# A change to a kernel

A Trainium2 kernel in raw Bass. Each change is traced through the code before it is run; then its result is given, and at the end why.

## The inputs

From the reference program:

~~~python
kernel_name = 'mk_xattn_ffn_d2_seqx_r8_2d5807'
~~~

The reference program's inputs, by name, type and shape:

~~~text
x: float32 [32, 128, 128]
ctx_1024: float32 [32, 128, 128]
L0_xattn_Wq: float32 [128, 128]
L0_xattn_Wk: float32 [128, 128]
L0_xattn_Wv: float32 [128, 128]
L0_xattn_Wo: float32 [128, 128]
L0_ffn_Wg: float32 [128, 8]
L0_ffn_bg: float32 [8]
L0_ffn_W1: float32 [8, 128, 256]
L0_ffn_b1: float32 [8, 256]
L0_ffn_W2: float32 [8, 256, 128]
L0_ffn_b2: float32 [8, 128]
L1_xattn_q_w: float32 [128, 128]
L1_xattn_q_b: float32 [128]
L1_xattn_k_w: float32 [128, 128]
L1_xattn_k_b: float32 [128]
L1_xattn_v_w: float32 [128, 128]
L1_xattn_v_b: float32 [128]
L1_xattn_o_w: float32 [128, 128]
L1_xattn_o_b: float32 [128]
L1_ffn_W1: float32 [512, 128]
L1_ffn_b1: float32 [512]
L1_ffn_W2: float32 [128, 512]
L1_ffn_b2: float32 [128]
~~~

## The kernel

This version passes the check below. Parts that the changes do not touch are left out, as marked.

~~~python
from contextlib import ExitStack
import concourse.bass as bass
from concourse import mybir
F32 = mybir.dt.float32
BF16 = mybir.dt.bfloat16
U32 = mybir.dt.uint32
U16 = mybir.dt.uint16
ACT = mybir.ActivationFunctionType
ALU = mybir.AluOpType
AX = mybir.AxisListType
B, S, D = 32, 128, 128
H = 16
DH = D // H
E = 8
HID = 256
NCH = HID // 128
G = 4
NG = B // G
F = 512
FC = F // 128
WINDOW = 64
EPS = 1e-5
QB = 127.0
MAGIC = 1.5 * 2.0 ** 23
SLOT = 64
ROWS = 6 * DH
Q_L, K_L = 4, 3
# ... lines 28 to 66 left out
def build(nc, t, out):
    ctx = ExitStack()
    with ctx:
        def sb(name, shape, dt=F32):
            return ctx.enter_context(nc.sbuf_tensor(name, shape, dt))
        def ps(name, shape, dt=F32):
            return ctx.enter_context(nc.psum_tensor(name, shape, dt))
        def sem(name):
            return ctx.enter_context(nc.semaphore(name))
        X = sb("X", [128, B, D])
        ctxT = sb("ctxT", [128, B, S])
        ident = sb("ident", [128, 128])
        identb = sb("identb", [128, 128], BF16)
        rope_c = [sb(f"rope_c{i}", [128, 2, DH]) for i in range(2)]
        rope_s = [sb(f"rope_s{i}", [128, 2, DH]) for i in range(2)]
        pick = sb("pick", [128, H, 128], BF16)
        mask = sb("mask", [128, 2, 128], BF16)
        iota = sb("iota", [128, E])
        ones = sb("ones", [1, 128])
        wq = [sb(f"wq{i}", [128, D]) for i in range(2)]
        wkv = [sb(f"wkv{i}", [128, 2 * D]) for i in range(2)]
        wo = [sb(f"wo{i}", [128, D]) for i in range(2)]
        qkvb = sb("qkvb", [1, 3 * D])
        ob = sb("ob", [1, D])
        wg = sb("wg", [128, E])
        bg = sb("bg", [1, E])
        w1 = sb("w1", [128, E, HID])
        b1 = sb("b1", [128, E, NCH])
        w2 = sb("w2", [128, E, NCH, D])
        b2 = sb("b2", [E, D])
# ... lines 97 to 122 left out
        QT = [sb(f"QT{i}", [128, H // 2, 128], BF16) for i in range(2)]
        KT = [sb(f"KT{i}", [128, H // 2, 128], BF16) for i in range(2)]
        V = [sb(f"V{i}", [128, H, 32]) for i in range(4)]
# ... lines 126 to 128 left out
        PT = [sb(f"PT{i}", [128, H // 2, 128]) for i in range(2)]
# ... lines 130 to 132 left out
        onT = sb("onT", [128, 128])
        xg = sb("xg", [128, G, D])
        xgT = [sb(f"xgT{i}", [128, G, 128]) for i in range(2)]
        logit = sb("logit", [128, G, E])
        top = sb("top", [128, G, 8])
        topi = sb("topi", [128, G, 8], U32)
        topf = sb("topf", [128, G, 8])
# ... lines 140 to 148 left out
        combT = [sb(f"combT{i}", [E, G, 128]) for i in range(2)]
        hid = [[sb(f"hid{i}{c}", [128, G, 128]) for c in range(NCH)] for i in range(2)]
# ... lines 151 to 166 left out
        M = [ps(f"M{i}", [128, 512]) for i in range(4)]
        Mb = [m[:, :].bitcast(BF16) for m in M]
        loaded_first = sem("loaded_first")
        loaded_x = sem("loaded_x")
        loaded = sem("loaded")
        consts_pool = sem("consts_pool")
        wabs_ready = sem("wabs_ready")
        wsum_ps = sem("wsum_ps")
        wstep = sem("wstep")
        w_ternary = sem("w_ternary")
        out_done = [sem(f"out_done{i}") for i in range(2)]
        LOADS_FIRST, LOADS_X, LOADS = 16 * 9, 16 * 3, 16 * 20
        stats_ready = [sem(f"stats_ready{i}") for i in range(4)]
        ln_step = [sem(f"ln_step{i}") for i in range(4)]
        ln_ready = [sem(f"ln_ready{i}") for i in range(4)]
        LN_STEPS = 7
        CONSTS = 13
        WARM_UP = 16
        layers = [AttentionEvents(sem, L) for L in range(2)]
        m_xg = sem("m_xg")
        m_xgT_ps = sem("m_xgT_ps")
        m_xgT_sb = sem("m_xgT_sb")
        m_logit_ps = sem("m_logit_ps")
        m_logit_sb = sem("m_logit_sb")
        m_top = sem("m_top")
        m_carry = sem("m_carry")
# ... lines 193 to 201 left out
        m_y_added = sem("m_y_added")
        GATE_STEPS = 9
# ... lines 204 to 223 left out
        def after(eng, s, v):
            if not isinstance(v, int) or v > 0:
                eng.wait_ge(s, v)
        def one(tensor, n):
            return tensor[:, bass.ds(n, 1)].rearrange("p a b -> p (a b)")
        def pipeline(eng, L, step):
            FIRST, LAST, LOOP0, TURNS = -5, B, 3, (5, 6)[L]
            def peeled(n):
                step(n, n % 4, lambda k: 0 <= n + k < B)
            for n in range(FIRST, LOOP0):
                peeled(n)
            if eng is nc.tensor:
                keep_warm(layers[L])
            with eng.Fori(LOOP0, LOOP0 + 4 * (TURNS - 1) + 1, 4) as n:
                for i in range(4):
                    step(n + i, (LOOP0 + i) % 4, lambda k: True)
            for n in range(LOOP0 + 4 * TURNS, LAST + 1):
                peeled(n)
# ... lines 242 to 258 left out
        def _(sp):
            def load(counter, *pairs):
                for dst, src in pairs:
                    sp.dma_start(dst, src).then_inc(counter, 16)
            load(loaded_first, (X[:, 0:4, :], t["x"][:, 0:4, :]), (ident[:, :], t["c_ident"]),
                 (ctxT[:, 0:4, :], t["ctxT"][:, 0:4, :]), (wq[0][:, :], t["wq0"]), (wkv[0][:, :], t["wkv0"]),
                 (rope_c[0][:, :, :], t["c_rope_c0"]), (rope_s[0][:, :, :], t["c_rope_s0"]),
                 (identb[:, :].bitcast(U16), t["c_identb"]), (pick[:, :, :].bitcast(U16), t["c_pick"]))
            load(loaded_x, (X[:, 4:, :], t["x"][:, 4:, :]), (ctxT[:, 4:, :], t["ctxT"][:, 4:, :]),
                 (wo[0][:, :], t["wo0"]))
            load(loaded, (mask[:, 0, :].bitcast(U16), t["c_mask_qk"]), (mask[:, 1, :].bitcast(U16), t["c_mask_kq"]),
                 (rope_c[1][:, :, :], t["c_rope_c1"]), (rope_s[1][:, :, :], t["c_rope_s1"]),
                 (iota[:, :], t["c_iota"]), (wq[1][:, :], t["wq1"]), (wkv[1][:, :], t["wkv1"]),
                 (wo[1][:, :], t["wo1"]), (qkvb[:, :], t["qkvb"]), (ob[:, :], t["ob"]), (wg[:, :], t["wg"]),
                 (bg[:, :], t["bg"]), (w1[:, :, :], t["w1"]), (b1[:, :, :], t["b1"]), (w2[:, :, :, :], t["w2"]),
                 (b2[:, :], t["b2"]), (fw1[:, :], t["fw1"]), (fw2[:, :, :], t["fw2"]),
                 (fb1[:, :], t["fb1"].broadcast_to([128, F])), (fb2[:, :], t["fb2"].broadcast_to([128, D])))
            with sp.Fori(0, B - 1, 2) as n:
                for p in range(2):
                    sp.wait_ge(f_out, n + (p + 1))
                    sp.dma_start(out[:, bass.ds(n + p, 1), :].rearrange("p a b -> p (a b)"),
                                 yout[p][:, :]).then_inc(out_done[p], 16)
            for p in range(2):
                sp.wait_ge(out_done[p], 16 * (B // 2))
        @block.gpsimd
        def _(pool):
            pool.memset(minus_half[:, :], -0.5).then_inc(consts_pool, 1)
            pool.memset(half[:, :], 0.5).then_inc(consts_pool, 1)
            for i in range(2):
                pool.memset(stack[i][:, :, :], 0.0).then_inc(consts_pool, 1)
            for i in range(4):
                pool.memset(V[i][:, :, :], 1.0).then_inc(consts_pool, 1)
            pool.memset(msplit[:, :], 0.0).then_inc(consts_pool, 1)
            pool.memset(ones[:, :], 1.0).then_inc(consts_pool, 1)
            pool.memset(onesq[:, :], 1.0).then_inc(consts_pool, 1)
            pool.memset(absmax[:, :, :], 1.0).then_inc(consts_pool, 1)
            pool.memset(magic[:, :], MAGIC).then_inc(consts_pool, 1)
            pool.wait_ge(consts_pool, CONSTS)
            pool.wait_ge(loaded, LOADS)
            def moments(k, j):
                base = j * LN_STEPS
                at = bass.ds(j * 2, 2)
                pool.wait_ge(stats_ready[k], j * 2 + 2)
                after(pool, ln_ready[k], j * 2)
                if k > 1 and isinstance(j, int) and j == 0:
                    pool.wait_ge(ln_ready[k - 2], B)
                ln_m, ln_d, ln_q, ln_d2, ln_q2, ln_d3, ln_v = ln_tmp[k % 2]
                pool.tensor_tensor(ln_m[:, :], stats[:, at, 1], stats[:, at, 4], ALU.add).then_inc(ln_step[k], 1)
                pool.tensor_tensor(ln_d[:, :], stats[:, at, 1], stats[:, at, 4], ALU.subtract).then_inc(ln_step[k], 1)
                pool.tensor_tensor(ln_q[:, :], stats[:, at, 2], stats[:, at, 5], ALU.add).then_inc(ln_step[k], 1)
                pool.wait_ge(ln_step[k], base + 3)
                pool.tensor_tensor(mean[:, at], ln_m[:, :], half[:, 0:2], ALU.mult).then_inc(ln_ready[k], 1)
                pool.tensor_scalar(ln_d2[:, :], ln_d[:, :], 0.5, None, ALU.mult).then_inc(ln_step[k], 1)
                pool.tensor_scalar(ln_q2[:, :], ln_q[:, :], 1.0 / D, EPS, ALU.mult, ALU.add).then_inc(ln_step[k], 1)
                pool.wait_ge(ln_step[k], base + 5)
                pool.tensor_tensor(ln_d3[:, :], ln_d2[:, :], ln_d2[:, :], ALU.mult).then_inc(ln_step[k], 1)
                pool.wait_ge(ln_step[k], base + 6)
                pool.tensor_tensor(ln_v[:, :], ln_d3[:, :], ln_q2[:, :], ALU.add).then_inc(ln_step[k], 1)
                pool.wait_ge(ln_step[k], base + 7)
                pool.tensor_tensor(rstd[:, at], ln_v[:, :], minus_half[:, 0:2], ALU.pow).then_inc(ln_ready[k], 1)
            def context(a, n, p):
                after(pool, a.proj_ps, n - 1)
                pool.tensor_copy(ctx_now[p][:, :], one(ctxT, n)).then_inc(a.ctx_ready, 1)
            def contexts(a, n):
                context(a, n, 0)
                context(a, n + 1, 1)
            a = layers[0]
            pool.wait_ge(loaded_first, LOADS_FIRST)
            contexts(a, 0)
            moments(0, 0)
            moments(0, 1)
            contexts(a, 2)
            pool.wait_ge(loaded_x, LOADS_X)
            moments(0, 2)
            contexts(a, 4)
            moments(0, 3)
            contexts(a, 6)
            moments(0, 4)
            moments(1, 0)
            with pool.Fori(1, B // 2 - 4) as j:
                moments(0, j + 4)
                contexts(a, j * 2 + 6)
                moments(1, j)
# ... lines 342 to 368 left out
        def _(pe):
            def turn_xn(a, k, p):
                pe.wait_ge(a.xn_ready, k + 1)
                after(pe, a.v_copied, k)
                pe.transpose(M[0][:, 0:128], xn[p % 2][:, :], ident[:, :]).then_inc(a.xnT_ps, 1)
            def project(a, L, k, p):
                pe.wait_ge(a.ctx_ready, k + 1)
                pe.wait_ge(a.xnT_sb, k + 1)
                if L == 1:
                    pe.matmul(M[0][:, 128:512], ones[0:1, :], qkvb[0:1, :], start=True, stop=False,
                              skip_group_check=True)
                pe.matmul(M[0][:, 128:256], xnT[p % 2][:, :], wq[L][:, :], start=(L == 0), stop=True,
                          skip_group_check=True)
                pe.matmul(M[0][:, 256:512], ctx_now[p % 2][:, :], wkv[L][:, :], start=(L == 0), stop=True,
                          skip_group_check=True).then_inc(a.proj_ps, 1)
            def turn_q(a, k, p):
                pe.wait_ge(a.l_ready, k + 1)
                after(pe, a.kT_sb, k)
                for j in range(H // 2):
                    mm = pe.transpose(Mb[1][:, j * 128:(j + 1) * 128],
                                      stack[p % 2][:, 2 * j:2 * j + 2, :].rearrange("p a b -> p (a b)"),
                                      identb[:, :])
                mm.then_inc(a.qT_ps, 1)
            def turn_k(a, k, p):
                pe.wait_ge(a.qT_sb, k + 1)
# ... lines 394 to 416 left out
            def turn_max(a, k):
                pe.wait_ge(a.ms_ready, k + 1)
                after(pe, a.oT_sb, k)
                pe.transpose(Mb[2][:, 0:128], msplit[:, :], identb[:, :]).then_inc(a.mT_ps, 1)
            def scores_turned(a, L, k, p, u):
                pe.wait_ge((a.max0, a.max1)[u], k + 1)
                if u == 0:
                    pe.wait_ge(a.mT_sb, k + 1)
                masked(L, 1, pairs[u])
                for i in range(4):
                    for b in range(2):
                        r, j = 64 * b, 4 * u + i
                        pe.matmul(pairs[u][:, b, i, :], KT[p % 2][r:r + ROWS, j, :], QT[p % 2][r:r + ROWS, j, :],
                                  start=(L == 0), stop=False, skip_group_check=True)
                        mm = pe.matmul(pairs[u][:, b, i, :], pick[r:r + 64, 2 * j + b, :], mT[r:r + 64, :],
                                       start=False, stop=True, skip_group_check=True)
                mm.then_inc((a.st0_ps, a.st1_ps)[u], 1)
            def weighted(a, k, p, u):
# ... lines 435 to 444 left out
                if u == 1:
                    mm.then_inc(a.pv1, 1)
            def turn_o(a, k):
                pe.wait_ge(a.oT_sb, k + 1)
                after(pe, a.x_done, k)
                for j in range(4):
                    mm = pe.transpose(M[3][:, j * 128:(j + 1) * 128], oT[:, j, :], ident[:, :])
                mm.then_inc(a.o_ps, 1)
            def turn_on(a, k):
                pe.wait_ge(a.on_ready, k + 1)
                pe.transpose(M[3][:, 0:128], on[:, :], ident[:, :]).then_inc(a.onT_ps, 1)
            def project_out(a, L, k):
                pe.wait_ge(a.onT_sb, k + 1)
                if L == 1:
                    pe.matmul(M[3][:, 128:256], ones[0:1, :], ob[0:1, :], start=True, stop=False,
                              skip_group_check=True)
                pe.matmul(M[3][:, 128:256], onT[:, :], wo[L][:, :], start=(L == 0), stop=True,
                          skip_group_check=True).then_inc(a.y_ps, 1)
            def attention(L):
                a = layers[L]
                def step(n, p, there):
                    if there(0):
                        scores_turned(a, L, n, p, 0)
                        scores_turned(a, L, n, p, 1)
                    if there(2):
                        turn_q(a, n + 2, p + 2)
                    if there(1):
                        scores(a, L, n + 1, p + 1, 0)
                    if there(4):
                        turn_xn(a, n + 4, p + 4)
                    if there(-1):
                        turn_on(a, n - 1)
                    if there(0):
                        weighted(a, n, p, 0)
                    if there(1):
                        scores(a, L, n + 1, p + 1, 1)
                    if there(0):
                        weighted(a, n, p, 1)
                    if there(2):
                        turn_k(a, n + 2, p + 2)
                    if there(-1):
                        project_out(a, L, n - 1)
                    if there(4):
                        project(a, L, n + 4, p + 4)
                    if there(1):
                        turn_max(a, n + 1)
                    if there(0):
                        turn_o(a, n)
                if L == 0:
                    pe.wait_ge(loaded_x, LOADS_X)
                pipeline(pe, L, step)
            def moe_front(g, p):
                pe.wait_ge(m_xg, (g + 1) * G)
                after(pe, m_xgT_sb, g)
                for b in range(G):
                    mm = pe.transpose(M[0][:, b * 128:(b + 1) * 128], xg[:, b, :], ident[:, :])
                mm.then_inc(m_xgT_ps, 1)
                pe.wait_ge(m_xgT_sb, g + 1)
                after(pe, m_combT_sb, g)
                for b in range(G):
                    pe.matmul(M[1][:, b * E:(b + 1) * E], ones[0:1, :], bg[0:1, :], start=True, stop=False,
                              skip_group_check=True)
                    mm = pe.matmul(M[1][:, b * E:(b + 1) * E], xgT[p][:, b, :], wg[:, :], start=False, stop=True,
                                   skip_group_check=True)
                mm.then_inc(m_logit_ps, 1)
            def moe_comb(g, p):
                pe.wait_ge(m_comb, g + 1)
                for b in range(G):
                    mm = pe.transpose(M[1][0:E, b * 128:(b + 1) * 128], comb[p][:, b, :], ident[:, :])
                mm.then_inc(m_combT_ps, 1)
            def moe_hidden(g, p, e):
                for c in range(NCH):
                    k = e * NCH + c
                    bank = pairs[e % 2][:, c, :, :]
                    after(pe, m_h_sb, g * (E * NCH) + (k - 2 * NCH + 1))
                    pe.matmul(bank, w1[:, e, c * 128:(c + 1) * 128], xgT[p][:, :, :], start=True,
                              stop=True).then_inc(m_h_ps, 1)
            def moe_out(g, e):
                j = e + 1
                after(pe, m_y_added, g * ((E + 1) * G) + (j - 1) * G)
                pe.wait_ge(m_h_sb, g * (E * NCH) + (e + 1) * NCH)
                for b in range(G):
                    for c in range(NCH):
                        mm = pe.matmul(M[2 + j % 2][:, b * 128:(b + 1) * 128], hid[e % 2][c][:, b, :],
                                       w2[:, e, c, :], start=(c == 0), stop=(c == NCH - 1), skip_group_check=True)
                mm.then_inc(m_y_ps, 1)
            def moe_bias(g, p):
                pe.wait_ge(m_combT_sb, g + 1)
                after(pe, m_y_added, g * ((E + 1) * G))
                for b in range(G):
                    mm = pe.matmul(M[2][:, b * 128:(b + 1) * 128], combT[p][:, b, :], b2[:, :], start=True,
                                   stop=True, skip_group_check=True)
                mm.then_inc(m_y_ps, 1)
            def moe():
                def step(g, p, front=True):
                    moe_bias(g, p)
                    moe_hidden(g, p, 0)
                    for e in range(1, E):
                        moe_hidden(g, p, e)
                        moe_out(g, e - 1)
                        if front and e == 2:
                            moe_front(g + 1, 1 - p)
                        if front and e == 5:
                            moe_comb(g + 1, 1 - p)
                    moe_out(g, E - 1)
                moe_front(0, 0)
                moe_comb(0, 0)
                step(0, 0)
                pe.wait_ge(wabs_ready, 2)
                pe.wait_ge(m_combT_sb, 2)
                pe.matmul(M[1][:, 0:2], onesq[:, :], wsum[:, :], start=True, stop=True).then_inc(wsum_ps, 1)
                pe.wait_ge(wstep, 1)
                with pe.Fori(1, NG - 2, 2) as g:
                    step(g, 1)
                    step(g + 1, 0)
                step(NG - 1, 1, front=False)
# ... lines 561 to 567 left out
            def ffn_down(n):
# ... lines 569 to 575 left out
                for c in range(FC):
                    mm = pe.matmul(M[3][:, 0:128], hqT[:, c, :], fw2q[:, c, :], start=(c == 0), stop=(c == FC - 1))
                mm.then_inc(f_y_ps, 1)
            def ffn():
                def step(n, p, there):
                    if there(-1):
                        ffn_down(n - 1)
                    if there(2):
                        ffn_up(n + 2)
                ffn_pipeline(pe, step)
            pe.wait_ge(loaded_first, LOADS_FIRST)
            pe.wait_ge(consts_pool, CONSTS)
            attention(0)
            pe.wait_ge(loaded, LOADS)
            moe()
            attention(1)
            pe.wait_ge(w_ternary, 2)
            ffn()
        @block.scalar
        def _(act):
# ... lines 596 to 630 left out
            def attention(L):
                a = layers[L]
                def step(n, p, there):
                    if there(3):
                        v_out(a, n + 3, p + 3)
                    if there(0):
                        exps(a, n, 0)
                        exps(a, n, 1)
                    if there(2):
                        qT_out(a, n + 2, p + 2)
                    if there(3):
                        high_parts(a, n + 3, p + 3)
                    if there(4):
                        xnT_out(a, n + 4, p + 4)
                    if there(-1):
                        onT_out(a, n - 1)
                    if there(0):
                        oT_out(a, n)
                    if there(2):
                        kT_out(a, n + 2, p + 2)
                pipeline(act, L, step)
            def moe_front(g, p):
                act.wait_ge(m_xgT_ps, g + 1)
                act.copy(xgT[p][:, :, :], M[0][:, :].rearrange("p (b q) -> p b q", b=G)).then_inc(m_xgT_sb, 1)
            def moe_gate(g):
                act.wait_ge(m_gate, g * GATE_STEPS + 1)
                act.activation(egap[:, :], gap[:, :], ACT.Exp).then_inc(m_egap, 1)
            def moe_combT(g, p):
                act.wait_ge(m_combT_ps, g + 1)
                act.copy(combT[p][:, :, :], M[1][0:E, :].rearrange("p (b q) -> p b q", b=G)).then_inc(m_combT_sb, 1)
            def moe_relu(g, e):
                for c in range(NCH):
                    act.wait_ge(m_h_ps, g * (E * NCH) + (e * NCH + c + 1))
                    after(act, m_y_ps, g * (E + 1) + e)
                    act.activation(hid[e % 2][c][:, :, :], pairs[e % 2][:, c, :, :], ACT.Relu,
                                   bias=b1[:, e, c:c + 1]).then_inc(m_h_sb, 1)
            def moe():
                def step(g, p, front=True):
                    moe_relu(g, 0)
                    for e in range(1, E):
                        moe_relu(g, e)
                        if front and e == 2:
                            moe_front(g + 1, 1 - p)
                            moe_gate(g + 1)
                        if front and e == 5:
                            moe_combT(g + 1, 1 - p)
                moe_front(0, 0)
                moe_gate(0)
                moe_combT(0, 0)
                step(0, 0)
                with act.Fori(1, NG - 2, 2) as g:
                    step(g, 1)
                    step(g + 1, 0)
                step(NG - 1, 1, front=False)
# ... lines 685 to 699 left out
            def ffn():
                def step(n, p, there):
                    if there(-1):
                        ffn_turned_h(n - 1)
                    if there(1):
                        ffn_gelu(n + 1, 1 - p)
                    if there(0):
                        ffn_round(n, p)
                    if there(2):
                        ffn_turned_x(n + 2)
                ffn_pipeline(act, step)
# ... lines 711 to 717 left out
        def _(dve):
# ... lines 719 to 781 left out
            O = M[3][:, :].rearrange("p (h d) -> p h d", h=H)
# ... lines 783 to 793 left out
            def first_stats(k):
                dve.bn_stats(one(stats, k), one(X, k)).then_inc(stats_ready[0], 1)
            def next_stats(a, ln, k):
                dve.wait_ge(a.x_done, k + 1)
                dve.bn_stats(one(stats, k), one(X, k)).then_inc(stats_ready[ln], 1)
            def attention(L):
                a = layers[L]
                def step(n, p, there):
                    if there(2):
                        rest(a, n + 2, p + 2)
                    if there(3):
                        rotate(a, L, n + 3)
                    if there(2):
                        middle_parts(a, n + 2, p + 2)
                    if there(-1):
                        denominators(a, n - 1)
                    if there(2):
                        low_parts(a, n + 2, p + 2)
                    if there(3):
                        rotated(a, n + 3)
                    if there(-1):
                        divide(a, n - 1)
                    if there(1):
                        maxima(a, n + 1, 0)
                        maxima(a, n + 1, 1)
                        max_high(a, n + 1)
                    if there(5):
                        normalise(a, L, n + 5, p + 5)
                    if there(1):
                        max_low(a, n + 1)
                    if there(-1):
                        residual(a, n - 1)
                    if there(1):
                        mT_out(a, n + 1)
                    if there(-1):
                        next_stats(a, 2 * L + 1, n - 1)
                    if L == 0 and there(9):
                        if isinstance(n, int) and n == -5:
                            dve.wait_ge(loaded_x, LOADS_X)
                        first_stats(n + 9)
                pipeline(dve, L, step)
            def moe_front(g, p):
                dve.wait_ge(ln_ready[1], g * G + G)
                after(dve, m_xgT_ps, g)
                for b in range(G):
                    normalised(xg[:, b, :], g * G + b).then_inc(m_xg, 1)
            def moe_gate(g, p):
                base = g * GATE_STEPS
                k = [0]
                def step(ins):
                    k[0] += 1
                    ins.then_inc(m_gate, 1)
                dve.wait_ge(m_logit_ps, g + 1)
                dve.tensor_copy(logit[:, :, :], M[1][:, 0:G * E].rearrange("p (b e) -> p b e", b=G)
                                ).then_inc(m_logit_sb, 1)
                dve.wait_ge(m_logit_sb, g + 1)
                after(dve, m_carry, 2 * g)
                dve.memset(carry[:, 0:1], 0.0).then_inc(m_carry, 1)
                for b in range(G):
                    dve.max(top[:, b, :], logit[:, b, :]).then_inc(m_top, 1)
                dve.wait_ge(m_top, (g + 1) * G)
                after(dve, m_carry, 2 * g)
                dve.memset(carry[:, 1:2], 0.0).then_inc(m_carry, 1)
                for b in range(G):
                    dve.max_index(topi[:, b, :], top[:, b, :], logit[:, b, :]).then_inc(m_topi, 1)
                after(dve, m_egap, g)
                step(dve.tensor_tensor(gap[:, :], top[:, :, 1], top[:, :, 0], ALU.subtract))
                dve.wait_ge(m_topi, (g + 1) * G)
                step(dve.tensor_copy(topf[:, :, :], topi[:, :, :]))
                dve.wait_ge(m_egap, g + 1)
                step(dve.tensor_scalar(egap1[:, :], egap[:, :], 1.0, None, ALU.add))
                dve.wait_ge(m_gate, base + 3)
                step(dve.reciprocal(w_first[:, :], egap1[:, :]))
                wide = iota[:, :].unsqueeze(1).broadcast_to([128, G, E])
                step(dve.tensor_tensor(pick1[:, :, :], wide, topf[:, :, 0:1].broadcast_to([128, G, E]), ALU.is_equal))
                step(dve.tensor_tensor(pick2[:, :, :], wide, topf[:, :, 1:2].broadcast_to([128, G, E]), ALU.is_equal))
                dve.wait_ge(m_gate, base + 6)
                step(dve.tensor_tensor(w_second[:, :], egap[:, :], w_first[:, :], ALU.mult))
                step(dve.tensor_tensor(pick1[:, :, :], pick1[:, :, :],
                                       w_first[:, :].unsqueeze(2).broadcast_to([128, G, E]), ALU.mult))
                dve.wait_ge(m_gate, base + 8)
                step(dve.tensor_tensor(pick2[:, :, :], pick2[:, :, :],
                                       w_second[:, :].unsqueeze(2).broadcast_to([128, G, E]), ALU.mult))
                assert k[0] == GATE_STEPS
                dve.wait_ge(m_gate, base + 9)
                dve.tensor_tensor(comb[p][:, :, :], pick1[:, :, :], pick2[:, :, :], ALU.add).then_inc(m_comb, 1)
            def moe_add(g, p, j):
                base = g * ((E + 1) * G)
                dve.wait_ge(m_y_ps, g * (E + 1) + (j + 1))
                for b in range(G):
                    after(dve, m_y_added, base + ((j - 1) * G + b + 1) if j > 0 else 0)
                    if j > 0:
                        dve.wait_ge(m_comb, g + 1)
                    Y = M[2 + j % 2][:, b * 128:(b + 1) * 128]
                    x = one(X, g * G + b)
                    if j == 0:
                        dve.tensor_tensor(x, Y, x, ALU.add).then_inc(m_y_added, 1)
                    else:
                        dve.scalar_tensor_tensor(x, Y, comb[p][:, b, j - 1:j], x, ALU.mult,
                                                 ALU.add).then_inc(m_y_added, 1)
            def moe_stats(g):
                dve.wait_ge(m_y_added, (g + 1) * ((E + 1) * G))
                for b in range(G):
                    dve.bn_stats(one(stats, g * G + b), one(X, g * G + b)).then_inc(stats_ready[2], 1)
            def moe():
                def step(g, p, front=True):
                    moe_add(g, p, 0)
                    for e in range(1, E):
                        moe_add(g, p, e)
                        if front and e == 1:
                            moe_front(g + 1, 1 - p)
                        if front and e == 2:
                            moe_gate(g + 1, 1 - p)
                    moe_add(g, p, E)
                    moe_stats(g)
                moe_front(0, 0)
                moe_gate(0, 0)
                step(0, 0)
                ternary_weights()
                with dve.Fori(1, NG - 2, 2) as g:
                    step(g, 1)
                    step(g + 1, 0)
                step(NG - 1, 1, front=False)
# ... lines 917 to 920 left out
            def ffn_x_max(n, p):
                dve.wait_ge(f_xn, n + 1)
                dve.tensor_reduce(absmax[:, p, 0:1], fxn[:, :], AX.X, ALU.max,
                                  apply_absolute_value=True).then_inc(f_x_max, 1)
            def ffn_h_max(n, p):
                dve.wait_ge(f_gelu, n + 1)
                dve.tensor_reduce(absmax[:, p, 1:2], hact[p][:, :], AX.X, ALU.max,
                                  apply_absolute_value=True).then_inc(f_h_max, 1)
            def ffn_scales(n, p, there, between):
                if there(2):
                    dve.wait_ge(f_x_max, n + 3)
                if there(0):
                    dve.wait_ge(f_h_max, n + 1)
                dve.tensor_scalar(unit[:, p, :], absmax[:, p, :], EPS, 1.0 / QB, ALU.max, ALU.mult).then_inc(f_unit, 1)
                between()
                dve.wait_ge(f_unit, n + 3)
                dve.reciprocal(inverse[:, p, :], unit[:, p, :]).then_inc(f_inverse, 1)
                dve.tensor_tensor(outscale[:, p, :], unit[:, p, :], wscale[:, :], ALU.mult).then_inc(f_outscale, 1)
            def ffn_round_x(n, p):
                dve.wait_ge(f_inverse, n + 1)
                dve.tensor_scalar(fxr[:, :], fxn[:, :], inverse[:, p, 0:1], MAGIC, ALU.mult, ALU.add).then_inc(f_xr, 1)
                dve.wait_ge(f_xr, n + 1)
                after(dve, f_xqT_ps, n)
                dve.tensor_scalar(fxq[:, :], fxr[:, :], MAGIC, QB, ALU.subtract, ALU.min).then_inc(f_xq, 1)
            def ffn_hidden(n, p):
                dve.wait_ge(f_h_ps, n + 1)
                dve.wait_ge(f_outscale, n + 1)
                after(dve, f_gelu, n - 1)
                dve.scalar_tensor_tensor(hpre[p][:, :], M[1][:, :], outscale[:, p, 0:1], fb1[:, :], ALU.mult,
                                         ALU.add).then_inc(f_hpre, 1)
            def ffn_round_h(n):
                dve.wait_ge(f_hr, n + 1)
                after(dve, f_hqT_ps, n)
                dve.tensor_scalar(hq[:, :], hround[:, :], MAGIC, QB, ALU.subtract, ALU.min).then_inc(f_hq, 1)
            def ffn_out(n, p):
                dve.wait_ge(f_y_ps, n + 1)
                dve.wait_ge(f_xb, n + 1)
                dve.wait_ge(f_outscale, n + 3)
                after(dve, out_done[p], (n - p) * 8)
                dve.scalar_tensor_tensor(yout[p][:, :], M[3][:, 0:128], outscale[:, p, 1:2], xb[:, :], ALU.mult,
                                         ALU.add).then_inc(f_out, 1)
            def ffn():
                def step(n, p, there):
                    q = 1 - p
                    def previous_out():
                        if there(-1):
                            ffn_out(n - 1, q)
                    if there(-1):
                        ffn_round_h(n - 1)
                    if there(2):
                        ffn_normalise(n + 2, p)
                    if there(0):
                        ffn_h_max(n, p)
                    if there(2):
                        ffn_x_max(n + 2, p)
                    if there(1):
                        ffn_hidden(n + 1, q)
                    if there(0) or there(2):
                        ffn_scales(n, p, there, previous_out)
                    else:
                        previous_out()
                    if there(2):
                        ffn_round_x(n + 2, p)
                ffn_pipeline(dve, step)
            def ternary_weights():
                for i, w in enumerate((fw1[:, :], fw2[:, :, :].rearrange("p c d -> p (c d)"))):
                    dve.tensor_reduce(wsum[:, i:i + 1], w, AX.X, ALU.add, apply_absolute_value=True).then_inc(wabs_ready, 1)
                dve.wait_ge(wsum_ps, 1)
                dve.tensor_scalar(wscale[:, :], M[1][:, 0:2], 1.0 / (D * F), EPS, ALU.mult, ALU.max).then_inc(wstep, 1)
                dve.wait_ge(wstep, 1)
                dve.reciprocal(wrecip[:, :], wscale[:, :]).then_inc(wstep, 1)
                dve.wait_ge(wstep, 2)
                for i, (w, wqt) in enumerate(((fw1[:, :], fw1q[:, :]),
                                              (fw2[:, :, :].rearrange("p c d -> p (c d)"),
                                               fw2q[:, :, :].rearrange("p c d -> p (c d)")))):
                    dve.tensor_scalar(w, w, wrecip[:, i:i + 1], MAGIC, ALU.mult, ALU.add).then_inc(wstep, 1)
                    dve.wait_ge(wstep, 3 + 2 * i)
                    dve.tensor_scalar(wtmp[:, :], w, MAGIC, 1.0, ALU.subtract, ALU.min).then_inc(wstep, 1)
                    dve.wait_ge(wstep, 4 + 2 * i)
                    last = dve.tensor_scalar(wqt, wtmp[:, :], -1.0, None, ALU.max)
                    last.then_inc(w_ternary, 1)
                    dve.wait_ge(w_ternary, 1 + i)
# ... lines 1003 to 1011 left out
def constants():
# ... lines 1013 to 1026 left out
    pick = np.zeros((2, 64, H, 128), np.float32)
# ... lines 1028 to 1036 left out
    out["c_iota"] = np.tile(np.arange(E, dtype=np.float32), (128, 1))
    return out
def kernel(**inputs):
# ... lines 1040 to 1045 left out
    arrays = {
# ... lines 1047 to 1051 left out
        "wq1": a["L1_xattn_q_w"].T,
        "wkv1": np.concatenate([a["L1_xattn_k_w"].T, a["L1_xattn_v_w"].T], 1),
        "wo1": a["L1_xattn_o_w"].T,
        "qkvb": np.concatenate([a["L1_xattn_q_b"], a["L1_xattn_k_b"], a["L1_xattn_v_b"]])[None],
        "ob": a["L1_xattn_o_b"][None],
        "wg": a["L0_ffn_Wg"],
        "bg": a["L0_ffn_bg"][None],
        "w1": a["L0_ffn_W1"].transpose(1, 0, 2),
        "b1": a["L0_ffn_b1"].reshape(E, NCH, 128).transpose(2, 0, 1),
        "w2": a["L0_ffn_W2"].reshape(E, NCH, 128, D).transpose(2, 0, 1, 3),
# ... lines 1062 to 1070 left out
    t = {k: nc.dram_tensor(f"in_{k}", v.shape, mb.dt.from_np(v.dtype), kind="ExternalInput").ap()
         for k, v in arrays.items()}
    out = nc.dram_tensor("out_x", (S, B, D), mb.dt.float32, kind="ExternalOutput").ap()
# ... lines 1074 to 1077 left out
~~~

## The check

Each version is built for the chip and then run in the instruction-level simulator with its race detector on. The run must end, and the outputs must be finite and agree with the reference within bounds. A version can fail by a data race, a semaphore race, a deadlock, NaN or inf, wrong values, a read of memory that it has not written, or a refusal by the build. The simulator fills memory that was never written with NaN and refuses most reads of bytes that still belong to an earlier tile.

## Change 1, to the kernel above

~~~diff
--- before.py
+++ after.py
@@ -82,14 +82,16 @@
         pick = sb("pick", [128, H, 128], BF16)
         mask = sb("mask", [128, 2, 128], BF16)
         iota = sb("iota", [128, E])
-        ones = sb("ones", [1, 128])
         wq = [sb(f"wq{i}", [128, D]) for i in range(2)]
         wkv = [sb(f"wkv{i}", [128, 2 * D]) for i in range(2)]
         wo = [sb(f"wo{i}", [128, D]) for i in range(2)]
-        qkvb = sb("qkvb", [1, 3 * D])
-        ob = sb("ob", [1, D])
+        biases = sb("biases", [1, 4 * D])
+        bias_rest = sb("bias_rest", [1, 2, 4 * D])
+        bias_parts = sb("bias_parts", [1, 3, 4 * D], BF16)
+        bias3 = sb("bias3", [3, 4 * D], BF16)
+        ones3 = sb("ones3", [3, 128], BF16)
         wg = sb("wg", [128, E])
-        bg = sb("bg", [1, E])
+        bg = sb("bg", [E, 1])
         w1 = sb("w1", [128, E, HID])
         b1 = sb("b1", [128, E, NCH])
         w2 = sb("w2", [128, E, NCH, D])
@@ -133,6 +135,7 @@
         onT = sb("onT", [128, 128])
         xg = sb("xg", [128, G, D])
         xgT = [sb(f"xgT{i}", [128, G, 128]) for i in range(2)]
+        lT = sb("lT", [E, G, 128])
         logit = sb("logit", [128, G, E])
         top = sb("top", [128, G, 8])
         topi = sb("topi", [128, G, 8], U32)
@@ -170,12 +173,15 @@
         loaded_x = sem("loaded_x")
         loaded = sem("loaded")
         consts_pool = sem("consts_pool")
+        bias_step = sem("bias_step")
+        bias3_ready = sem("bias3_ready")
         wabs_ready = sem("wabs_ready")
         wsum_ps = sem("wsum_ps")
         wstep = sem("wstep")
         w_ternary = sem("w_ternary")
         out_done = [sem(f"out_done{i}") for i in range(2)]
-        LOADS_FIRST, LOADS_X, LOADS = 16 * 9, 16 * 3, 16 * 20
+        LOADS_FIRST, LOADS_X, LOADS = 16 * 8, 16 * 4, 16 * 19
+        AHEAD = 8
         stats_ready = [sem(f"stats_ready{i}") for i in range(4)]
         ln_step = [sem(f"ln_step{i}") for i in range(4)]
         ln_ready = [sem(f"ln_ready{i}") for i in range(4)]
@@ -186,6 +192,8 @@
         m_xg = sem("m_xg")
         m_xgT_ps = sem("m_xgT_ps")
         m_xgT_sb = sem("m_xgT_sb")
+        m_lT_ps = sem("m_lT_ps")
+        m_lT_sb = sem("m_lT_sb")
         m_logit_ps = sem("m_logit_ps")
         m_logit_sb = sem("m_logit_sb")
         m_top = sem("m_top")
@@ -260,19 +268,22 @@
             def load(counter, *pairs):
                 for dst, src in pairs:
                     sp.dma_start(dst, src).then_inc(counter, 16)
-            load(loaded_first, (X[:, 0:4, :], t["x"][:, 0:4, :]), (ident[:, :], t["c_ident"]),
-                 (ctxT[:, 0:4, :], t["ctxT"][:, 0:4, :]), (wq[0][:, :], t["wq0"]), (wkv[0][:, :], t["wkv0"]),
+            load(loaded_first, (X[:, 0:AHEAD, :], t["x"][:, 0:AHEAD, :]), (ident[:, :], t["c_ident"]),
+                 (ctxT[:, 0:AHEAD, :], t["ctxT"][:, 0:AHEAD, :]), (wq[0][:, :], t["wq0"]), (wkv[0][:, :], t["wkv0"]),
                  (rope_c[0][:, :, :], t["c_rope_c0"]), (rope_s[0][:, :, :], t["c_rope_s0"]),
-                 (identb[:, :].bitcast(U16), t["c_identb"]), (pick[:, :, :].bitcast(U16), t["c_pick"]))
-            load(loaded_x, (X[:, 4:, :], t["x"][:, 4:, :]), (ctxT[:, 4:, :], t["ctxT"][:, 4:, :]),
-                 (wo[0][:, :], t["wo0"]))
+                 (identb[:, :].bitcast(U16), t["c_identb"]))
+            load(loaded_x, (pick[:, :, :].bitcast(U16), t["c_pick"]), (X[:, AHEAD:, :], t["x"][:, AHEAD:, :]),
+                 (ctxT[:, AHEAD:, :], t["ctxT"][:, AHEAD:, :]), (wo[0][:, :], t["wo0"]))
             load(loaded, (mask[:, 0, :].bitcast(U16), t["c_mask_qk"]), (mask[:, 1, :].bitcast(U16), t["c_mask_kq"]),
                  (rope_c[1][:, :, :], t["c_rope_c1"]), (rope_s[1][:, :, :], t["c_rope_s1"]),
                  (iota[:, :], t["c_iota"]), (wq[1][:, :], t["wq1"]), (wkv[1][:, :], t["wkv1"]),
-                 (wo[1][:, :], t["wo1"]), (qkvb[:, :], t["qkvb"]), (ob[:, :], t["ob"]), (wg[:, :], t["wg"]),
+                 (wo[1][:, :], t["wo1"]), (biases[:, :], t["biases"]), (wg[:, :], t["wg"]),
                  (bg[:, :], t["bg"]), (w1[:, :, :], t["w1"]), (b1[:, :, :], t["b1"]), (w2[:, :, :, :], t["w2"]),
                  (b2[:, :], t["b2"]), (fw1[:, :], t["fw1"]), (fw2[:, :, :], t["fw2"]),
                  (fb1[:, :], t["fb1"].broadcast_to([128, F])), (fb2[:, :], t["fb2"].broadcast_to([128, D])))
+            sp.wait_ge(bias_step, 5)
+            for i in range(3):
+                sp.dma_start(bias3[i:i + 1, :], bias_parts[0:1, i, :]).then_inc(bias3_ready, 16)
             with sp.Fori(0, B - 1, 2) as n:
                 for p in range(2):
                     sp.wait_ge(f_out, n + (p + 1))
@@ -289,12 +300,11 @@
             for i in range(4):
                 pool.memset(V[i][:, :, :], 1.0).then_inc(consts_pool, 1)
             pool.memset(msplit[:, :], 0.0).then_inc(consts_pool, 1)
-            pool.memset(ones[:, :], 1.0).then_inc(consts_pool, 1)
+            pool.memset(ones3[:, :], 1.0).then_inc(consts_pool, 1)
             pool.memset(onesq[:, :], 1.0).then_inc(consts_pool, 1)
             pool.memset(absmax[:, :, :], 1.0).then_inc(consts_pool, 1)
             pool.memset(magic[:, :], MAGIC).then_inc(consts_pool, 1)
             pool.wait_ge(consts_pool, CONSTS)
-            pool.wait_ge(loaded, LOADS)
             def moments(k, j):
                 base = j * LN_STEPS
                 at = bass.ds(j * 2, 2)
@@ -328,13 +338,13 @@
             moments(0, 0)
             moments(0, 1)
             contexts(a, 2)
-            pool.wait_ge(loaded_x, LOADS_X)
             moments(0, 2)
             contexts(a, 4)
             moments(0, 3)
             contexts(a, 6)
             moments(0, 4)
             moments(1, 0)
+            pool.wait_ge(loaded_x, LOADS_X)
             with pool.Fori(1, B // 2 - 4) as j:
                 moments(0, j + 4)
                 contexts(a, j * 2 + 6)
@@ -375,7 +385,7 @@
                 pe.wait_ge(a.ctx_ready, k + 1)
                 pe.wait_ge(a.xnT_sb, k + 1)
                 if L == 1:
-                    pe.matmul(M[0][:, 128:512], ones[0:1, :], qkvb[0:1, :], start=True, stop=False,
+                    pe.matmul(M[0][:, 128:512], ones3[:, :], bias3[:, 0:3 * D], start=True, stop=False,
                               skip_group_check=True)
                 pe.matmul(M[0][:, 128:256], xnT[p % 2][:, :], wq[L][:, :], start=(L == 0), stop=True,
                           skip_group_check=True)
@@ -456,13 +466,15 @@
             def project_out(a, L, k):
                 pe.wait_ge(a.onT_sb, k + 1)
                 if L == 1:
-                    pe.matmul(M[3][:, 128:256], ones[0:1, :], ob[0:1, :], start=True, stop=False,
+                    pe.matmul(M[3][:, 128:256], ones3[:, :], bias3[:, 3 * D:], start=True, stop=False,
                               skip_group_check=True)
                 pe.matmul(M[3][:, 128:256], onT[:, :], wo[L][:, :], start=(L == 0), stop=True,
                           skip_group_check=True).then_inc(a.y_ps, 1)
             def attention(L):
                 a = layers[L]
                 def step(n, p, there):
+                    if L == 0 and isinstance(n, int) and n == 0:
+                        pe.wait_ge(loaded_x, LOADS_X)
                     if there(0):
                         scores_turned(a, L, n, p, 0)
                         scores_turned(a, L, n, p, 1)
@@ -490,21 +502,21 @@
                         turn_max(a, n + 1)
                     if there(0):
                         turn_o(a, n)
-                if L == 0:
-                    pe.wait_ge(loaded_x, LOADS_X)
                 pipeline(pe, L, step)
-            def moe_front(g, p):
+            def moe_turn_x(g):
                 pe.wait_ge(m_xg, (g + 1) * G)
-                after(pe, m_xgT_sb, g)
+                after(pe, m_lT_sb, g)
                 for b in range(G):
                     mm = pe.transpose(M[0][:, b * 128:(b + 1) * 128], xg[:, b, :], ident[:, :])
                 mm.then_inc(m_xgT_ps, 1)
+            def moe_logits(g, p):
                 pe.wait_ge(m_xgT_sb, g + 1)
+                pe.matmul(M[0][0:E, :], wg[:, :], xgT[p][:, :, :], start=True, stop=True).then_inc(m_lT_ps, 1)
+            def moe_turn_logits(g):
+                pe.wait_ge(m_lT_sb, g + 1)
                 after(pe, m_combT_sb, g)
                 for b in range(G):
-                    pe.matmul(M[1][:, b * E:(b + 1) * E], ones[0:1, :], bg[0:1, :], start=True, stop=False,
-                              skip_group_check=True)
-                    mm = pe.matmul(M[1][:, b * E:(b + 1) * E], xgT[p][:, b, :], wg[:, :], start=False, stop=True,
+                    mm = pe.matmul(M[1][:, b * E:(b + 1) * E], lT[:, b, :], ident[0:E, 0:E], start=True, stop=True,
                                    skip_group_check=True)
                 mm.then_inc(m_logit_ps, 1)
             def moe_comb(g, p):
@@ -519,35 +531,41 @@
                     after(pe, m_h_sb, g * (E * NCH) + (k - 2 * NCH + 1))
                     pe.matmul(bank, w1[:, e, c * 128:(c + 1) * 128], xgT[p][:, :, :], start=True,
                               stop=True).then_inc(m_h_ps, 1)
-            def moe_out(g, e):
+            def moe_out(g, p, e):
                 j = e + 1
                 after(pe, m_y_added, g * ((E + 1) * G) + (j - 1) * G)
                 pe.wait_ge(m_h_sb, g * (E * NCH) + (e + 1) * NCH)
                 for b in range(G):
                     for c in range(NCH):
-                        mm = pe.matmul(M[2 + j % 2][:, b * 128:(b + 1) * 128], hid[e % 2][c][:, b, :],
+                        mm = pe.matmul(M[2 + (j + p) % 2][:, b * 128:(b + 1) * 128], hid[e % 2][c][:, b, :],
                                        w2[:, e, c, :], start=(c == 0), stop=(c == NCH - 1), skip_group_check=True)
                 mm.then_inc(m_y_ps, 1)
             def moe_bias(g, p):
                 pe.wait_ge(m_combT_sb, g + 1)
-                after(pe, m_y_added, g * ((E + 1) * G))
+                after(pe, m_y_added, g * ((E + 1) * G) - G)
                 for b in range(G):
-                    mm = pe.matmul(M[2][:, b * 128:(b + 1) * 128], combT[p][:, b, :], b2[:, :], start=True,
+                    mm = pe.matmul(M[2 + p][:, b * 128:(b + 1) * 128], combT[p][:, b, :], b2[:, :], start=True,
                                    stop=True, skip_group_check=True)
                 mm.then_inc(m_y_ps, 1)
             def moe():
                 def step(g, p, front=True):
+                    moe_hidden(g, p, 0)
                     moe_bias(g, p)
-                    moe_hidden(g, p, 0)
                     for e in range(1, E):
                         moe_hidden(g, p, e)
-                        moe_out(g, e - 1)
+                        moe_out(g, p, e - 1)
                         if front and e == 2:
-                            moe_front(g + 1, 1 - p)
-                        if front and e == 5:
+                            moe_turn_x(g + 1)
+                        if front and e == 3:
+                            moe_logits(g + 1, 1 - p)
+                        if front and e == 4:
+                            moe_turn_logits(g + 1)
+                        if front and e == 6:
                             moe_comb(g + 1, 1 - p)
-                    moe_out(g, E - 1)
-                moe_front(0, 0)
+                    moe_out(g, p, E - 1)
+                moe_turn_x(0)
+                moe_logits(0, 0)
+                moe_turn_logits(0)
                 moe_comb(0, 0)
                 step(0, 0)
                 pe.wait_ge(wabs_ready, 2)
@@ -588,6 +606,7 @@
             attention(0)
             pe.wait_ge(loaded, LOADS)
             moe()
+            pe.wait_ge(bias3_ready, 16 * 3)
             attention(1)
             pe.wait_ge(w_ternary, 2)
             ffn()
@@ -652,6 +671,10 @@
             def moe_front(g, p):
                 act.wait_ge(m_xgT_ps, g + 1)
                 act.copy(xgT[p][:, :, :], M[0][:, :].rearrange("p (b q) -> p b q", b=G)).then_inc(m_xgT_sb, 1)
+            def moe_logits(g):
+                act.wait_ge(m_lT_ps, g + 1)
+                act.activation(lT[:, :, :], M[0][0:E, :].rearrange("p (b q) -> p b q", b=G), ACT.Identity,
+                               bias=bg[:, 0:1]).then_inc(m_lT_sb, 1)
             def moe_gate(g):
                 act.wait_ge(m_gate, g * GATE_STEPS + 1)
                 act.activation(egap[:, :], gap[:, :], ACT.Exp).then_inc(m_egap, 1)
@@ -671,10 +694,14 @@
                         moe_relu(g, e)
                         if front and e == 2:
                             moe_front(g + 1, 1 - p)
+                        if front and e == 3:
+                            moe_logits(g + 1)
+                        if front and e == 4:
                             moe_gate(g + 1)
-                        if front and e == 5:
+                        if front and e == 6:
                             moe_combT(g + 1, 1 - p)
                 moe_front(0, 0)
+                moe_logits(0)
                 moe_gate(0)
                 moe_combT(0, 0)
                 step(0, 0)
@@ -828,7 +855,7 @@
                     if there(-1):
                         next_stats(a, 2 * L + 1, n - 1)
                     if L == 0 and there(9):
-                        if isinstance(n, int) and n == -5:
+                        if isinstance(n, int) and n + 9 == AHEAD:
                             dve.wait_ge(loaded_x, LOADS_X)
                         first_stats(n + 9)
                 pipeline(dve, L, step)
@@ -884,7 +911,7 @@
                     after(dve, m_y_added, base + ((j - 1) * G + b + 1) if j > 0 else 0)
                     if j > 0:
                         dve.wait_ge(m_comb, g + 1)
-                    Y = M[2 + j % 2][:, b * 128:(b + 1) * 128]
+                    Y = M[2 + (j + p) % 2][:, b * 128:(b + 1) * 128]
                     x = one(X, g * G + b)
                     if j == 0:
                         dve.tensor_tensor(x, Y, x, ALU.add).then_inc(m_y_added, 1)
@@ -902,7 +929,7 @@
                         moe_add(g, p, e)
                         if front and e == 1:
                             moe_front(g + 1, 1 - p)
-                        if front and e == 2:
+                        if front and e == 4:
                             moe_gate(g + 1, 1 - p)
                     moe_add(g, p, E)
                     moe_stats(g)
@@ -910,6 +937,7 @@
                 moe_gate(0, 0)
                 step(0, 0)
                 ternary_weights()
+                split_biases()
                 with dve.Fori(1, NG - 2, 2) as g:
                     step(g, 1)
                     step(g + 1, 0)
@@ -962,9 +990,9 @@
             def ffn():
                 def step(n, p, there):
                     q = 1 - p
-                    def previous_out():
-                        if there(-1):
-                            ffn_out(n - 1, q)
+                    def hidden():
+                        if there(1):
+                            ffn_hidden(n + 1, q)
                     if there(-1):
                         ffn_round_h(n - 1)
                     if there(2):
@@ -973,15 +1001,25 @@
                         ffn_h_max(n, p)
                     if there(2):
                         ffn_x_max(n + 2, p)
-                    if there(1):
-                        ffn_hidden(n + 1, q)
                     if there(0) or there(2):
-                        ffn_scales(n, p, there, previous_out)
-                    else:
-                        previous_out()
+                        ffn_scales(n, p, there, hidden)
+                    if there(-1):
+                        ffn_out(n - 1, q)
                     if there(2):
                         ffn_round_x(n + 2, p)
                 ffn_pipeline(dve, step)
+            def split_biases():
+                dve.tensor_copy(bias_parts[:, 0, :], biases[:, :]).then_inc(bias_step, 1)
+                dve.wait_ge(bias_step, 1)
+                dve.tensor_tensor(bias_rest[:, 0, :], biases[:, :], bias_parts[:, 0, :], ALU.subtract
+                                  ).then_inc(bias_step, 1)
+                dve.wait_ge(bias_step, 2)
+                dve.tensor_copy(bias_parts[:, 1, :], bias_rest[:, 0, :]).then_inc(bias_step, 1)
+                dve.wait_ge(bias_step, 3)
+                dve.tensor_tensor(bias_rest[:, 1, :], bias_rest[:, 0, :], bias_parts[:, 1, :], ALU.subtract
+                                  ).then_inc(bias_step, 1)
+                dve.wait_ge(bias_step, 4)
+                dve.tensor_copy(bias_parts[:, 2, :], bias_rest[:, 1, :]).then_inc(bias_step, 1)
             def ternary_weights():
                 for i, w in enumerate((fw1[:, :], fw2[:, :, :].rearrange("p c d -> p (c d)"))):
                     dve.tensor_reduce(wsum[:, i:i + 1], w, AX.X, ALU.add, apply_absolute_value=True).then_inc(wabs_ready, 1)
@@ -1052,10 +1090,9 @@
         "wq1": a["L1_xattn_q_w"].T,
         "wkv1": np.concatenate([a["L1_xattn_k_w"].T, a["L1_xattn_v_w"].T], 1),
         "wo1": a["L1_xattn_o_w"].T,
-        "qkvb": np.concatenate([a["L1_xattn_q_b"], a["L1_xattn_k_b"], a["L1_xattn_v_b"]])[None],
-        "ob": a["L1_xattn_o_b"][None],
+        "biases": np.concatenate([a[f"L1_xattn_{x}_b"] for x in "qkvo"])[None],
         "wg": a["L0_ffn_Wg"],
-        "bg": a["L0_ffn_bg"][None],
+        "bg": a["L0_ffn_bg"][:, None],
         "w1": a["L0_ffn_W1"].transpose(1, 0, 2),
         "b1": a["L0_ffn_b1"].reshape(E, NCH, 128).transpose(2, 0, 1),
         "w2": a["L0_ffn_W2"].reshape(E, NCH, 128, D).transpose(2, 0, 1, 3),
~~~

### Trace

1. Hunks in order.
 - SBUF: `ones`, `qkvb`, `ob` go. `biases`, `bias_rest`, `bias_parts`, `bias3`, `ones3` and `lT` come. `bg` becomes [E, 1].
 - Semaphores: `bias_step`, `bias3_ready`, `m_lT_ps`, `m_lT_sb`. Load totals become 8, 4 and 19 DMAs, and `AHEAD = 8`.
 - SP: `pick` moves to `loaded_x`, X and ctxT split at 8, and three DMAs fill `bias3`.
 - Pool: `ones3` memset; the `loaded` wait goes and the `loaded_x` wait moves later.
 - PE: bf16 bias matmuls; the `loaded_x` wait moves to n == 0; `moe_front` becomes three functions; M[2]/M[3] parity uses p; `moe_hidden(0)` precedes `moe_bias`; `bias3_ready` wait.
 - ACT: new `moe_logits`; gate and combT move to e = 4 and 6.
 - DVE: `loaded_x` wait at n + 9 == 8; Y parity; gate at e == 4; `split_biases`; FFN order of hidden and out.
 - Host: `biases` and `bg` arrays.

2. Load counts. First: X, ident, ctxT, wq0, wkv0, rope_c0, rope_s0, identb = 8. X group: pick, X, ctxT, wo0 = 4. Rest: 2 masks, 2 ropes, iota, wq1, wkv1, wo1, biases, wg, bg, w1, b1, w2, b2, fw1, fw2, fb1, fb2 = 19. All three agree. CONSTS stays 13: 2 + 2 + 4 + 5.

3. Is anything at index 8 or above touched early? Pool calls `contexts` at 0, 2, 4, 6, so ctxT 0..7; the loop's j = 1 gives index 8, after `pool.wait_ge(loaded_x, LOADS_X)`. On DVE, n = -5 gives `first_stats(4)`, n = -2 gives 7, and n = -1 waits before `first_stats(8)`. That n is a Python int, since peeled steps cover -5..2. `normalise` takes k = n + 5, so at n = -1 it reaches only 4.

4. Does PE read `pick` or `wo[0]` before its wait? The printed reader of `pick` is `scores_turned`, first called at n = 0 just after the new wait. `project_out(0)` runs at n = 1. `scores(0)` runs at n = -1 and its body is left out; it makes the scores whose maxima are taken before `pick` can apply them. `keep_warm` comes after n = 2. Nothing printed reads either one early.

5. Removed `loaded` wait on Pool. Its printed work reads stats, `half`, `minus_half` and ctxT, none of them in that group. Later Pool work is left out, but `moments(2, ...)` waits on `stats_ready[2]`, which follows the MoE, which follows PE's `pe.wait_ge(loaded, LOADS)`.

6. The bias split. DVE reads `biases` after MoE group 0, so the load is ordered by PE's wait through `m_logit_ps`. Each dependent DVE operation waits on `bias_step` 1 to 4. SP waits for 5, then sends three [1, 512] bf16 rows. PE waits 48 on `bias3_ready`, the full total of three DMAs, so sharing one semaphore is sound here: the Trainium skill's DMA page says only full counts mean landed data. SP's only later work is output, which needs the FFN, so no cycle arises. Three bf16 parts carry about 24 bits; `ones3` [3, 128] against `bias3` [3, 384] or [3, 128] sums them in fp32. The parts reach partitions 1 and 2 by DMA, not by a compute engine.

7. New logits path. `wg` [128, 8] stationary and `xgT` 512 columns moving give [8, 512] fp32, exactly one bank. The output is a 2-D view against a 3-D moving operand; element counts match at 512, and the Trainium skill does not say that the shapes must match. ACT adds `bg[:, 0:1]` on 8 partitions, loaded before PE entered `moe`. Then `lT[:, b, :]` [8, 128] against `ident[0:E, 0:E]` gives [128, 8], the transposed logits, with start=True per block and nothing accumulating.

8. Reuse of M[0], `lT` and M[1]. `moe_turn_x(g)` waits `m_lT_sb` >= g, so ACT has read the previous logits. `moe_logits` waits `m_xgT_sb` >= g + 1, so the copy out is finished before M[0] is overwritten. ACT rewrites `lT` only after a later PE matmul signals `m_lT_ps`, and matmuls complete in order. M[1] is guarded by `after(pe, m_combT_sb, g)`; `moe_comb` waits for `m_comb`, after DVE's logit copy. The `wsum` matmul waits for combT 2 and is followed by `wstep` 1.

9. Bank parity. With p = 0, j = 0..8 uses banks 2,3,...,2; with p = 1 it uses 3,2,...,3. Group 1's bias goes to M[3] and waits 36 - 4 = 32, exactly group 0's j = 7, which used M[3]. DVE may still read j = 8 in M[2], a different bank. Out j = 1 of group 1 goes to M[2] and waits 36, so j = 8 is done. A middle group 4 (p = 0) waits 140 = 108 + 32, and group 7 waits 248 = 216 + 32. At g = 0 the value -4 is skipped, while combT 1 already follows attention. For j >= 2 the wait covers j - 2. DVE's Y uses the same formula.

10. `moe_hidden(g, 0)` before bias: for g = 1, k = 0 waits 13, the relu of k = 12 on that bank. `xgT` was already awaited in `moe_logits`. Group 7 ends in M[3], but attention 1's writes of M[2] and M[3] follow DVE signals such as `ms_ready`, issued after `moe_stats` waited for every add.

11. Is there a cycle in the shifted fronts? DVE front after add 1 needs PE out(0), at e = 1. PE turn_x is at e = 2, ACT front after relu 2, PE logits at e = 3, ACT logits after relu 3, PE turn_logits at e = 4. DVE gate after add 4 needs out(3), issued before turn_logits at e = 4. ACT gate then needs only DVE's subtraction. PE out(5) needs `m_y_added` base + 20, reached before DVE's gate, and relu 5, which ACT reaches after its gate. PE comb then meets `m_comb`, and ACT combT follows relu 6, whose `m_y_ps` value base + 6 comes from out(4). Every producer is earlier.

12. FFN reorder. `hidden` is called only inside `ffn_scales`, so is one lost? `there(1)` holds for n = -1..30; at -1 `there(2)` holds, at 30 `there(0)` holds. None is lost. At step n hidden(n+1) waits `f_outscale` n + 2, given by step n - 1, and reads slot q while scales writes slot p. `ffn_out(n-1)` also reads q and needs n + 2. Step 32 has only out, still called. PE down(n-1) needs `hq` from the start of DVE step n; h for n + 1 came in PE step n - 1. No cycle shows. Guards in `ffn_up`, `ffn_down`, `ffn_gelu` and `ffn_normalise` are left out.

13. Weighing. No printed line yields a fault. The riskiest new access is the group bias matmul into M[2+p] while DVE still drains the previous j = 8; `after(pe, m_y_added, g * ((E + 1) * G) - G)` with the p parity closes it. Remaining doubt lies in the mixed-rank matmul operands and the left-out bodies. The forecast is a pass.

Verdict before the run: it passes the check (chance of passing: 85 in 100).

### Result

The version passed the check.

## Why change 1 passed

A near version failed with a semaphore race:

~~~text
SemaphoreRace: Activation (I-5423) waits for semaphore $102 loaded >= 288, which can be met by SP (I-64) (incremented it to 16), SP (I-65) (incremented it to 32), SP (I-66) (incremented it to 48), SP (I-67) (incremented it to 64), SP (I-68) (incremented it to 80), SP (I-69) (incremented it to 96), SP (I-70) (incremented it to 112), SP (I-71) (incremented it to 128), SP (I-72) (incremented it to 144), SP (I-73) (incremented it to 160), SP (I-74) (incremented it to 176), SP (I-75) (incremented it to 192), SP (I-76) (incremented it to 208), SP (I-77) (incremented it to 224), SP (I-78) (incremented it to 240), SP (I-79) (incremented it to 256), SP (I-80) (incremented it to 272), SP (I-81) (incre [cut]
~~~

From that version to this one:

~~~diff
--- before.py
+++ after.py
@@ -181,5 +181,5 @@
         w_ternary = sem("w_ternary")
         out_done = [sem(f"out_done{i}") for i in range(2)]
-        LOADS_FIRST, LOADS_X, LOADS = 16 * 8, 16 * 4, 16 * 18
+        LOADS_FIRST, LOADS_X, LOADS = 16 * 8, 16 * 4, 16 * 19
         AHEAD = 8
         stats_ready = [sem(f"stats_ready{i}") for i in range(4)]
@@ -517,5 +517,6 @@
                 after(pe, m_combT_sb, g)
                 for b in range(G):
-                    mm = pe.transpose(M[1][:, b * E:(b + 1) * E], lT[:, b, :], ident[0:E, 0:E])
+                    mm = pe.matmul(M[1][:, b * E:(b + 1) * E], lT[:, b, :], ident[0:E, 0:E], start=True, stop=True,
+                                   skip_group_check=True)
                 mm.then_inc(m_logit_ps, 1)
             def moe_comb(g, p):
~~~

The easiest place to break is the completion count for the bulk load. `qkvb` and `ob` merge into `biases`, so the `load(loaded, ...)` call falls from 20 DMAs to 19. The passing version has `LOADS = 16 * 19`, which is 304, every increment that SP gives `loaded`.

The near version had `16 * 18`, or 288, against the same 19 DMAs. The message names Activation waiting for `loaded >= 288`, which any large enough mix of the increments can meet, so one load may still be in flight when the wait passes. The ACT line that waits is left out; the message supplies it.

The rule comes from the message (a wait that different increments, with no order among them, can meet) and from the Trainium skill's DMA page: the writes of DMAs in flight are not ordered among themselves, and only the full total means that all data has landed. Nothing shows which load would have been late.

The other totals agree: 8 and 4 DMAs for `loaded_first` and `loaded_x`, and three DMAs against `pe.wait_ge(bias3_ready, 16 * 3)`.

The bank rotation is the other real risk. `after(pe, m_y_added, g * ((E + 1) * G) - G)`, with `M[2 + p]`, lets the bias matmul start once the add j = 7 has drained its bank.

On a chip. No chip run of this version is shown, and a pass in the simulator leaves that open.

The trace in hindsight. The forecast was right. Step 2 decided it: it listed the DMAs of each group and matched 8, 4 and 19 to the constants, the exact count the near version got wrong. Step 9 closed the bank reuse with 32, 140 and 248, all of which recount correctly. Step 12's "Step 32 has only out" is too short: the printed step also calls `ffn_round_h(n - 1)` there. Step 5 argued the removed Pool wait partly over left-out Pool work, and step 12 left the guards of the FFN helpers open; step 4 rested on an unseen `scores`. The result settles these for the simulator, together with the mixed-rank operands in `moe_logits`, which the build accepts.

To carry over. When loads that share one completion semaphore are merged, split or moved between groups, recount the DMAs in each group and check that the awaited total is 16 times that number, since, with no order among the loads, a smaller total can be met with a load still in flight.
